# A change to a kernel

A Trainium2 kernel in raw Bass. Each change is traced through the code before it is run; then its result is given, and at the end why.

## The inputs

From the reference program:

~~~python
kernel_name = 'mk_gnn_preln_d1_gnn_r8_a946c1'
~~~

The reference program's inputs, by name, type and shape:

~~~text
x: float32 [12500, 256]
src: int32 [212500]
dst: int32 [212500]
L0_gnn_g0: float32 [256]
L0_gnn_b0: float32 [256]
L0_gnn_W1a: float32 [256, 256]
L0_gnn_b1a: float32 [256]
L0_gnn_g1: float32 [256]
L0_gnn_bt1: float32 [256]
L0_gnn_W1b: float32 [256, 256]
L0_gnn_b1b: float32 [256]
L0_gnn_W2a: float32 [256, 256]
L0_gnn_b2a: float32 [256]
L0_gnn_g2: float32 [256]
L0_gnn_bt2: float32 [256]
L0_gnn_W2b: float32 [256, 256]
L0_gnn_b2b: float32 [256]
~~~

## The kernel

This version passes the check below. Parts that the changes do not touch are left out, as marked.

~~~python
import math
from contextlib import ExitStack
import concourse.bass as bass
from concourse import mybir
P = 128
N = 12500
D = 256
E = 212500
KC = D // P
LN_EPS = 1e-5
BN_EPS = 1e-5
NB = (N + P - 1) // P
NPAD = NB * P
LAST = N - (NB - 1) * P
CH = 7
NCH = NB // CH
LB = NCH // 2
NPAIR = NB // 2
PB = 4
G = 8
GE = G * P
NG = (E + GE - 1) // GE
TAIL = E - (NG - 1) * GE
R = 4
RW = 272
# ... lines 26 to 40 stand in the diff
ACT = mybir.ActivationFunctionType
def build(nc, x, src, dst, g0, b0, W1a, b1a, g1, bt1, W1b, b1b, W2a, b2a, g2, bt2, W2b, b2b, out):
    tables = [nc.dram_tensor(f"node_rows_{i}", (NPAD, D), F32, kind="Internal").ap() for i in range(2)]
    layers = [(W1a, b1a, g1, bt1, W1b, b1b), (W2a, b2a, g2, bt2, W2b, b2b)]
    ctx = ExitStack()
    with ctx:
        def sb(name, shape, dt=F32):
            return ctx.enter_context(nc.sbuf_tensor(name, shape, dt))
        def pb(name, shape):
            return ctx.enter_context(nc.psum_tensor(name, shape, F32))
        def sem(name):
# ... lines 52 to 68 stand in the diff
        ident = sb("ident", [P, P])
        ones = sb("ones", [P, P])
# ... lines 71 to 88 stand in the diff
        is_general = sb("is_general", [1, 1], I32)
        w_a = [sb(f"w_a{i}", [P, KC, D]) for i in range(2)]
        w_b = [sb(f"w_b{i}", [P, KC, D]) for i in range(2)]
# ... lines 92 to 108 left out
        diag = sb("diag", [P, 2, KC, P])
        affine_rows = sb("affine_rows", [P, 2, D])
        agg_ps = [pb(f"agg_ps{i}", [P, 512]) for i in range(2)]
# ... lines 112 to 114 left out
        set_ps = pb("set_ps", [P, 512])
        pair_ps = tr_ps + mm_ps
        x_loaded = [sem(f"x_loaded{i}") for i in range(LB)]
        edges_loaded = sem("edges_loaded")
        consts_loaded = sem("consts_loaded")
        pool_consts = sem("pool_consts")
        pool_setup = sem("pool_setup")
        setup_done = sem("setup_done")
        setup_products = sem("setup_products")
        walk_ready = sem("walk_ready")
# ... lines 125 to 128 left out
        ln_rooted = sem("ln_rooted")
        bn_rooted = sem("bn_rooted")
# ... lines 131 to 137 stand in the diff
        sums_added = sem("sums_added")
        pairs_placed = sem("pairs_placed")
        pairs_done = sem("pairs_done")
        pairs_added = sem("pairs_added")
# ... lines 142 to 172 left out
        def x_slot(i):
            return rows[:, i * CH * D:(i + 1) * CH * D].rearrange("p (k f) -> p k f", f=D)
        def at(table, i):
# ... lines 176 to 229 stand in the diff
                sp.dma_start(bias_b[i][:, :], bb.partition_broadcast(P)).then_inc(consts_loaded, 16)
# ... lines 231 to 242 stand in the diff
            load_again(1)
            for c in range(NCH):
                sp.wait_ge(y_out, NB + (c + 1) * CH)
                if c < NCH - 1:
                    sp.dma_start(dram_chunk(out, c), chunk_of(c)).then_inc(out_stored, 16)
                if c < NCH - 3:
                    load_again(c + 2)
                if c == NCH - 3:
                    for dram, sbuf in short_chunk(x, x_slot(1)):
                        sp.dma_start(sbuf, dram).then_inc(x_again[1], 16)
            for dram, sbuf in short_chunk(out, chunk_of(NCH - 1)):
                sp.dma_start(dram, sbuf).then_inc(out_stored, 16)
# ... lines 255 to 261 stand in the diff
            pool.iota(part_col[:, :], [[1, 1]], base=0, channel_multiplier=1, allow_small_or_imprecise_dtypes=True)
            pool.iota(block_start[:, :], [[P, NB]], base=0, channel_multiplier=0, allow_small_or_imprecise_dtypes=True)
# ... lines 264 to 271 stand in the diff
                ins.then_inc(pool_setup, 1)
# ... lines 273 to 298 stand in the diff
                            bass.IndirectOffsetOnAxis(src_all[:, g * G + j:g * G + j + 1], 0)
# ... lines 300 to 313 stand in the diff
            for c in range(NC_G):
                pe.matmul(agg_ps[0][:, c * P:(c + 1) * P], ones[:, :], diag[:, 0, c, :], start=(c == 0), stop=False,
                          skip_group_check=True)
            for c in range(NC_G):
                mm = pe.matmul(agg_ps[0][0:1, D + c * P:D + (c + 1) * P], first_block[:, c:c + 1], ident[:, :],
                               start=False, stop=(c == NC_G - 1), skip_group_check=True)
# ... lines 320 to 330 stand in the diff
                    pe.wait_ge(pair_measured, q - PB + 1)
                for u in range(2):
                    for k in range(KC):
                        at_col = (k * 2 + u) * P
                        mm = pe.transpose(pair_ps[q % PB][:, at_col:at_col + P], half_block(2 * q + u, k), ident[:, :])
                mm.then_inc(transposed, 1)
            def affine_to_rows():
                pe.wait_ge(bn_step, BN + 1)
                for v in range(2):
                    for k in range(KC):
                        mm = pe.matmul(set_ps[:, (v * KC + k) * P:(v * KC + k + 1) * P], ones[:, :], diag[:, v, k, :],
                                       start=(v + k == 0), stop=(v + k == KC), skip_group_check=True)
                mm.then_inc(setup_products, 1)
# ... lines 344 to 355 stand in the diff
                        of = node_major[:, par, k * P:(k + 1) * P] if layer == 0 else half_block(b, k)
                        mm = pe.transpose(tr_ps[par][:, k * P:(k + 1) * P], of, ident[:, :])
                    mm.then_inc(sum_transposed, 1)
                def first_product(b, par):
                    pe.wait_ge(sum_taken, b + (layer * NB + 3))
                    pe.wait_ge(z_kept, b + (layer * NB + 1))
                    for o in range(KC):
                        for k in range(KC):
                            mm = pe.matmul(mm_ps[par][:, o * P:(o + 1) * P], w_a[layer][:, k, o * P:(o + 1) * P],
                                           feat_major[:, par, k, :], start=(o == 0 and k == 0),
                                           stop=(o == KC - 1 and k == KC - 1), skip_group_check=True)
                    mm.then_inc(z_done, 1)
                def sum_complete(b):
# ... lines 369 to 399 stand in the diff
                            pe.wait_ge(sum_ready, b + 1)
                        transpose_sum(b, b % 2)
# ... lines 402 to 420 left out
        def _(act):
# ... lines 422 to 426 left out
            def normalize(i, k):
# ... lines 428 to 432 left out
                ins.then_inc(h_ready, 1)
# ... lines 434 to 438 left out
                normalize(i, LB - 1)
# ... lines 440 to 449 stand in the diff
                             tr_ps[b % 2][:, 0:D]).then_inc(sum_taken, 1)
                def keep_z(b):
# ... lines 452 to 455 left out
                    ins.then_inc(z_kept, 1)
# ... lines 457 to 470 left out
        def _(dve):
# ... lines 472 to 513 left out
            done = 0
            def setup(ins):
# ... lines 516 to 566 stand in the diff
                for h in range(G // 4):
                    of = pair_ps[c * (G // 4) + h][:, :].rearrange("p (j g) -> p j g", g=P)
                    ins = dve.tensor_copy(to[:, h * 4:h * 4 + 4, :], of[:, :, 0:n])
            ins.then_inc(walk_ready, 1)
# ... lines 571 to 578 left out
            def scale_and_shift(which, gamma, beta):
# ... lines 580 to 595 left out
                dve.tensor_tensor(bn_shift[:, :], bn_shift[:, :], beta, ALU.add).then_inc(bn_step, 1)
                dve.wait_ge(bn_step, base + 4)
            def affine_rows_of_h():
# ... lines 599 to 601 left out
                for v, column in enumerate((bn_scale, bn_shift)):
# ... lines 603 to 609 stand in the diff
                dve.tensor_tensor(onehot[:, g % 2, :, :],
# ... lines 611 to 616 stand in the diff
                    place(layer, 1)
            def walk(layer):
                width = D + 1 if layer == 0 else D
# ... lines 620 to 626 stand in the diff
                                                 ALU.mult, ALU.add).then_inc(sums_added, 1)
                def hand_over(b, par):
                    dve.wait_ge(sum_transposed, b + 1)
                    dve.tensor_tensor(scaled[:, par, :], block_of(b), affine_rows[:, 0, :], ALU.mult).then_inc(sum_scaled, 1)
                    dve.wait_ge(sum_scaled, b + 1)
                    dve.scalar_tensor_tensor(node_major[:, par, :], affine_rows[:, 1, :], acc[:, bass.ds(b * DP + D, 1)],
                                             scaled[:, par, :], ALU.mult, ALU.add).then_inc(sum_ready, 1)
                def measure_kept(b):
# ... lines 635 to 645 stand in the diff
                                    hand_over(b, b % 2)
                        for b in BLOCKS_AFTER[g - 4] if g >= 4 else []:
# ... lines 648 to 653 stand in the diff
                                dve.scalar_tensor_tensor(
                                    onehot[:, j, :, :],
# ... lines 656 to 658 left out
                                    ALU.subtract, ALU.is_equal).then_inc(pairs_placed, 1)
# ... lines 660 to 716 left out
~~~

## The check

Each version is built for the chip and then run in the instruction-level simulator with its race detector on. The run must end, and the outputs must be finite and agree with the reference within bounds. A version can fail by a data race, a semaphore race, a deadlock, NaN or inf, wrong values, a read of memory that it has not written, or a refusal by the build. The simulator fills memory that was never written with NaN and refuses most reads of bytes that still belong to an earlier tile. The race detector takes semaphore waits and drains, with what follows from them, as order. Queue order serves between TensorE's matmuls and transposes, except in the row-tile case below; on another engine it does not order a compute instruction's write after an earlier compute instruction's read, whatever the distance. It also counts as data races, when nothing orders them, two engines on one PSUM bank and 32-partition quadrant, reads included; two matmuls from different row tiles of one tiling mode into one bank and quadrant; and two Pool instructions in which different Q7 cores both read or both write the same 16 partitions, the cores being counted from each operand's start partition. A wait on an engine's compute instruction covers its earlier compute instructions. Most reads of SBUF or PSUM bytes last written under another tensor's name are refused, padding included.

## Change 1, to the kernel above

~~~diff
--- before.py
+++ after.py
@@ -26,15 +26,34 @@
 DP = 260
 NALL = NG * NB
 NC_G = (NG + P - 1) // P
-SRC_CUTS = (0, 4 * R, 16 * R, 32 * R, NG)
-PAD_DST = NPAD + 8 * P
 FAR = 1.0e6
+PLAIN = 24
+FIRST = PLAIN * GE
+STEP = 64
+STRIDE = GE + STEP
+REACH = 95
+WIN = STRIDE + 2 * REACH
+SHIFTS = 8
+NGR = 197
 NODES_PER_GROUP = GE * N / E
-SLACK = 128.0
-BLOCK_END = [min(NG - 1, math.ceil((P * (b + 1) + SLACK) / NODES_PER_GROUP) - 1) for b in range(NB)]
-BLOCKS_AFTER = [[b for b in range(NB) if BLOCK_END[b] == g] for g in range(NG)]
-assert NB % (2 * CH) == 0 and NG % R == 0 and TAIL < GE and NG < NC_G * P
-assert len(BLOCKS_AFTER[NG - 1]) == 2 and max(len(x) for x in BLOCKS_AFTER[:NG - 1]) == 1
+FIRST_NODE = FIRST * N / E
+NODE_TOL = 32
+BASE_MAX = float(N - 100)
+LEAST = [max(STEP * (g - PLAIN) + FIRST_NODE - NODE_TOL - REACH, g * NODES_PER_GROUP - P) for g in range(NGR)]
+MOST = [LEAST[g] + 2 * NODE_TOL + 2 ** SHIFTS for g in range(NGR)]
+BLOCK_END = [max(g for g in range(NGR) if LEAST[g] < P * (b + 1)) for b in range(NB)]
+BLOCKS_AFTER = [[b for b in range(NB) if BLOCK_END[b] == g] for g in range(NGR)]
+BLOCKS_REACHED = [min(NB, int(MOST[g] // P) + 2) for g in range(NGR)]
+SLOT = [g % R if g < NGR else R - 2 + (g - NGR) % 2 for g in range(NG)]
+SLOT_BEFORE = [max([h for h in range(g) if SLOT[h] == SLOT[g]], default=None) for g in range(NG)]
+QUADS = NGR // R
+PREP_GROUPS = [(max(PLAIN, c * P), min(NGR, (c + 1) * P)) for c in range(NC_G)]
+PREP_STAGES = SHIFTS + 8
+PREP_AT = [{i + 2: i for i in range(PREP_STAGES)}, {2 * i + 40: i for i in range(PREP_STAGES)}]
+assert NB % (2 * CH) == 0 and TAIL < GE and NG < NC_G * P
+assert E - N + FIRST_NODE + NODE_TOL <= NGR * GE and STEP + 2 * REACH < 2 ** SHIFTS
+assert len(BLOCKS_AFTER[NGR - 1]) == 2 and max(len(x) for x in BLOCKS_AFTER[:NGR - 1]) == 1
+assert max(PREP_AT[0]) < PLAIN - R and max(PREP_AT[1]) < P - R
 F32 = mybir.dt.float32
 I32 = mybir.dt.int32
 ALU = mybir.AluOpType
@@ -52,17 +71,33 @@
             return ctx.enter_context(nc.semaphore(name))
         acc = sb("acc", [P, (NB + 1) * DP])
         rows = sb("rows", [P, R * G * RW])
+        def ring_rows(i, width):
+            at = i * NC_G * (GE + 1)
+            return rows[:, at:at + NC_G * width].rearrange("p (c e) -> p c e", e=width)
+        dst_full = ring_rows(0, GE + 1)
+        dst_given = dst_full[:, :, 0:GE]
+        node_steps, src_rows, src_above = [ring_rows(i, GE) for i in range(1, 4)]
         edge_ints = sb("edge_ints", [P, NC_G * GE], I32)
-        dst_int = edge_ints[:, :].rearrange("p (c e) -> p c e", e=GE)
+        src_int = edge_ints[:, :].rearrange("p (c e) -> p c e", e=GE)
         src_all = edge_ints[:, 0:NG * G]
+        window_ints = sb("window_ints", [P, NC_G * (GE + 1)], I32)
+        dst_int = window_ints[:, :].rearrange("p (c e) -> p c e", e=GE + 1)
         dst_all = sb("dst_all", [P, NG * G])
         work = sb("work", [P, 2 * NC_G * GE])
         dst_rows = work[:, 0:NC_G * GE].rearrange("p (c e) -> p c e", e=GE)
         edge_tmp = work[:, NC_G * GE:2 * NC_G * GE].rearrange("p (c e) -> p c e", e=GE)
         node_major = work[:, 0:2 * D].rearrange("p (u f) -> p u f", f=D)
-        feat_major = work[:, 2 * D:(2 + CH) * D].rearrange("p (u k f) -> p u k f", k=KC, f=P)
-        pre_relu = work[:, (2 + CH) * D:(4 + CH) * D].rearrange("p (u f) -> p u f", f=D)
-        scaled = work[:, (4 + CH) * D:(6 + CH) * D].rearrange("p (u f) -> p u f", f=D)
+        scaled = work[:, 2 * D:4 * D].rearrange("p (u f) -> p u f", f=D)
+        feat_major = work[:, 4 * D:(4 + CH) * D].rearrange("p (u k f) -> p u k f", k=KC, f=P)
+        pre_relu = work[:, (4 + CH) * D:(6 + CH) * D].rearrange("p (u f) -> p u f", f=D)
+        WIN_DST, WIN_TMP = 6 * D, 6 * D + WIN + 1
+        work_ints = work[:, :].bitcast(I32)
+        win_dst = work_ints[:, WIN_DST:WIN_DST + WIN + 1]
+        win_tmp = work_ints[:, WIN_TMP:WIN_TMP + WIN]
+        win_src = window_ints[:, 0:WIN]
+        group_dst = work[:, WIN_DST:WIN_DST + GE]
+        group_tmp = work[:, WIN_TMP:WIN_TMP + GE]
+        group_src = window_ints[:, :].bitcast(F32)[:, 0:GE]
         onehot = sb("onehot", [P, 2, G, P])
         iota_row = sb("iota_row", [P, P])
         part_col = sb("part_col", [P, 1])
@@ -71,18 +106,24 @@
         block_start = sb("block_start", [P, NB])
         block_starts_next = sb("block_starts_next", [P, NB - 1])
         group_no = sb("group_no", [P, NC_G])
-        passed = sb("passed", [P, NC_G, NB - 1])
         first_block = sb("first_block", [P, NC_G])
         first_lane = sb("first_lane", [P, NC_G])
-        least_dst = sb("least_dst", [P, NC_G])
-        group_span = sb("group_span", [P, NC_G, 2])
+        first_node = sb("first_node", [P, 1], I32)
+        first_node_col = sb("first_node_col", [P, 1])
+        window_ends = sb("window_ends", [P, NC_G, 2], I32)
+        ends_above = sb("ends_above", [P, NC_G, 2])
+        node_line = sb("node_line", [P, 5, NC_G])
+        window_base = sb("window_base", [P, NC_G])
+        offset_col = sb("offset_col", [P, 3])
+        regular = sb("regular", [P, 1])
+        self_scale = sb("self_scale", [P, NB])
+        self_tmp = sb("self_tmp", [P, NB])
         checks = sb("checks", [P, 8])
         check_sum = sb("check_sum", [P, 8])
         faults = sb("faults", [P, 1])
         keep = sb("keep", [P, 1])
         fold_from = sb("fold_from", [P, 1])
         group_base = sb("group_base", [P, NC_G])
-        shift = sb("shift", [P, 2, P])
         in_first = sb("in_first", [P, NG])
         in_second = sb("in_second", [P, NG])
         group_col = sb("group_col", [1, NG], I32)
@@ -131,7 +172,16 @@
         ln_ready = sem("ln_ready")
         h_ready = sem("h_ready")
         table_stored = sem("table_stored")
-        src_loaded = [sem(f"src_loaded{i}") for i in range(len(SRC_CUTS) - 1)]
+        src_transposed = sem("src_transposed")
+        src_ready = sem("src_ready")
+        src_plain = sem("src_plain")
+        windows_loaded = sem("windows_loaded")
+        windows_free = sem("windows_free")
+        prep_step = sem("prep_step")
+        prep_ready = sem("prep_ready")
+        prep_products = sem("prep_products")
+        self_ready = sem("self_ready")
+        self_added = sem("self_added")
         slot_landed = [sem(f"slot_landed{i}") for i in range(R)]
         onehot_ready = sem("onehot_ready")
         groups_done = sem("groups_done")
@@ -176,54 +226,55 @@
             return table[0:1, bass.ds(i, 1)]
         def tile_of(slot, t, width):
             return rows[:, (slot * G + t) * RW:(slot * G + t) * RW + width]
-        TAIL_DMAS = (TAIL // G > 0) + (TAIL % G > 0)
-        EDGE_DMAS = NC_G + 1
+        EDGE_DMAS = 2 * (NC_G + 1) + 1 + 4
+        WINDOW_DMAS = (4, 4)
         CONST_DMAS = 6 + 8
         BN = 4
-        POOL_LOADED = 5
+        POOL_LOADED = 4
         POOL_SETUP = 7
-        SETUP_CHECKED = 9
+        SETUP_CHECKED = 19
         SETUP_LANES = SETUP_CHECKED + 3 + NC_G
-        SETUP_FOLDED = SETUP_LANES + 3 + NC_G + 2
+        SETUP_FOLDED = SETUP_LANES + 4 + NC_G + 2
+        PREP_ROUNDS = 5
         def landed(layer, g):
-            return (layer * (NG // R) + g // R + 1) * (16 * G)
+            before = layer * SLOT.count(SLOT[g]) + SLOT[0:g].count(SLOT[g])
+            return (before + 1) * (16 * G)
+        def edge_rows(of, at, step, n, width):
+            return bass.AP(of.tensor, of.offset + at, [[step, n], [1, width]])
         block = ctx.enter_context(nc.Block())
         @block.sync
         def _(sp):
             for c in range(LB):
                 sp.dma_start(chunk_of(c), dram_chunk(x, c)).then_inc(x_loaded[c], 16)
             sp.wait_ge(pool_consts, 1)
+            for of, to, width in ((dst, dst_int, GE + 1), (src, src_int, GE)):
+                for c in range(NC_G):
+                    n = min(P, NG - 1 - c * P)
+                    sp.dma_start(to[0:n, c, 0:width], edge_rows(of, c * P * GE, GE, n, width)).then_inc(edges_loaded, 16)
+                last = (NG - 1) % P
+                sp.dma_start(to[last:last + 1, NC_G - 1, 0:TAIL], edge_rows(of, (NG - 1) * GE, GE, 1, TAIL)
+                             ).then_inc(edges_loaded, 16)
+            sp.dma_start(first_node[:, :], dst[FIRST:FIRST + 1].partition_broadcast(P)).then_inc(edges_loaded, 16)
+            def ends_of(at, step, n, apart, count):
+                return bass.AP(dst.tensor, dst.offset + at, [[step, n], [apart, count]])
+            low, rest = FIRST - REACH, P - PLAIN
+            full = NGR - 1 - P
+            for to, of in ((window_ends[0:PLAIN, 0, :], ends_of(0, GE, PLAIN, GE - 1, 2)),
+                           (window_ends[PLAIN:P, 0, :], ends_of(low, STRIDE, rest, WIN - 1, 2)),
+                           (window_ends[0:full, 1, :], ends_of(low + rest * STRIDE, STRIDE, full, WIN - 1, 2)),
+                           (window_ends[full:full + 1, 1, 0:1], ends_of(low + (rest + full) * STRIDE, STRIDE, 1, 1, 1))):
+                sp.dma_start(to, of, allow_slow_non_contiguous=True).then_inc(edges_loaded, 16)
             for c in range(LB - 1):
                 sp.wait_ge(x_loaded[c], 16)
                 sp.dma_start(chunk_of(LB + c), dram_chunk(x, LB + c)).then_inc(x_loaded[c], 16)
             sp.wait_ge(x_loaded[LB - 1], 16)
             for dram, sbuf in short_chunk(x, chunk_of(NCH - 1)):
                 sp.dma_start(sbuf, dram).then_inc(x_loaded[LB - 1], 16)
-            for c in range(NC_G):
-                n = min(P, NG - 1 - c * P)
-                sp.dma_start(dst_int[0:n, c, :], dst[c * P * GE:(c * P + n) * GE].rearrange("(g e) -> g e", e=GE)
-                             ).then_inc(edges_loaded, 16)
-            last = (NG - 1) % P
-            sp.dma_start(dst_int[last:last + 1, NC_G - 1, 0:TAIL], dst[(NG - 1) * GE:E].rearrange("(g e) -> g e", g=1)
-                         ).then_inc(edges_loaded, 16)
-            def load_src(piece):
-                g0, g1 = SRC_CUTS[piece], min(SRC_CUTS[piece + 1], NG - 1)
-                sp.dma_start(src_all[:, g0 * G:g1 * G].rearrange("p (g j) -> p g j", j=G),
-                             src[g0 * GE:g1 * GE].rearrange("(g p j) -> p g j", p=P, j=G)).then_inc(src_loaded[piece], 16)
-            def load_src_tail():
-                full, q, r = (NG - 1) * GE, TAIL // G, TAIL % G
-                last = src_all[:, (NG - 1) * G:NG * G]
-                if q:
-                    sp.dma_start(last[0:q, :], src[full:full + q * G].rearrange("(p j) -> p j", j=G)).then_inc(src_loaded[-1], 16)
-                if r:
-                    sp.dma_start(last[q:q + 1, 0:r], src[full + q * G:E].rearrange("(p j) -> p j", p=1)).then_inc(src_loaded[-1], 16)
             def store_rows(t, c, done, count):
                 sp.wait_ge(done, count)
                 sp.dma_start(dram_chunk(tables[t], c), chunk_of(c)).then_inc(table_stored, 16)
             for c in range(NCH):
                 store_rows(0, c, h_ready, c + 1)
-            sp.wait_ge(pool_setup, POOL_SETUP)
-            load_src(0)
             for i, (wa, _, _, _, wb, bb) in enumerate(layers):
                 sp.dma_start(w_a[i][:, :, :], wa.rearrange("(k p) f -> p k f", p=P)).then_inc(consts_loaded, 16)
                 sp.dma_start(w_b[i][:, :, :], wb.rearrange("(k p) f -> p k f", p=P)).then_inc(consts_loaded, 16)
@@ -231,12 +282,20 @@
             for i, v in enumerate((g0, b0, b1a, g1, bt1, b2a, g2, bt2)):
                 sp.dma_start(vec[:, i, :], v.rearrange("(k p) -> p k", p=P),
                              allow_slow_non_contiguous=True).then_inc(consts_loaded, 16)
-            for piece in range(1, len(SRC_CUTS) - 1):
-                load_src(piece)
-            load_src_tail()
+            sp.wait_ge(walk_ready, 1)
+            for of, to, width in ((dst, win_dst, WIN + 1), (src, win_src, WIN)):
+                sp.dma_start(to[0:PLAIN, 0:width], edge_rows(of, 0, STRIDE, PLAIN, width)).then_inc(windows_loaded, 16)
+                sp.dma_start(to[PLAIN:P, 0:width], edge_rows(of, low, STRIDE, rest, width)).then_inc(windows_loaded, 16)
+            sp.wait_ge(windows_free, 1)
+            for of, to, width in ((dst, win_dst, WIN + 1), (src, win_src, WIN)):
+                at_row = low + rest * STRIDE
+                sp.dma_start(to[0:full, 0:width], edge_rows(of, at_row, STRIDE, full, width)).then_inc(windows_loaded, 16)
+                at_row += full * STRIDE
+                sp.dma_start(to[full:full + 1, 0:E - at_row], edge_rows(of, at_row, STRIDE, 1, E - at_row)
+                             ).then_inc(windows_loaded, 16)
             for c in range(NCH):
                 store_rows(1, c, y_out, (c + 1) * CH)
-            sp.wait_ge(groups_done, 2 * NG)
+            sp.wait_ge(groups_done, NG + NGR)
             def load_again(c):
                 sp.dma_start(x_slot(c % 2), dram_chunk(x, c)).then_inc(x_again[c % 2], 16)
             load_again(0)
@@ -255,7 +314,9 @@
             sp.wait_ge(out_stored, 16 * (NCH + 1))
         @block.gpsimd
         def _(pool):
-            pool.memset(dst_int[:, NC_G - 1, :], PAD_DST)
+            pool.memset(dst_int[:, NC_G - 1, :], N)
+            pool.memset(src_int[:, NC_G - 1, :], 0)
+            pool.memset(window_ends[:, :, :], N)
             pool.memset(block_of(NB), 0.0)
             pool.memset(block_of(NB - 1), 0.0).then_inc(pool_consts, 1)
             pool.iota(iota_row[:, :], [[1, P]], base=0, channel_multiplier=0, allow_small_or_imprecise_dtypes=True)
@@ -264,8 +325,7 @@
             pool.iota(group_no[:, :], [[P, NC_G]], base=0, channel_multiplier=1, allow_small_or_imprecise_dtypes=True)
             pool.memset(checks[:, :], 0.0)
             pool.memset(ones[:, :], 1.0)
-            pool.memset(acc[:, :].rearrange("p (b f) -> p b f", f=DP)[:, :, D:D + 1], 1.0)
-            pool.memset(rows[:, :].rearrange("p (t w) -> p t w", w=RW)[:, :, D:D + 1], 1.0).then_inc(pool_consts, 1)
+            pool.memset(acc[:, :].rearrange("p (b f) -> p b f", f=DP)[:, :, D:D + 1], 1.0).then_inc(pool_consts, 1)
             done = 0
             def setup(ins):
                 nonlocal done
@@ -273,26 +333,33 @@
                 done += 1
             pool.wait_ge(pool_consts, 2)
             setup(pool.tensor_scalar(ident[:, :], iota_row[:, :], part_col[:, 0:1], None, ALU.is_equal))
-            setup(pool.tensor_scalar(shift[:, 0, :], iota_row[:, :], 1.0, part_col[:, 0:1], ALU.add, ALU.is_equal))
-            setup(pool.tensor_scalar(shift[:, 1, :], iota_row[:, :], part_col[:, 0:1], float(P - 1), ALU.subtract, ALU.is_equal))
             setup(pool.tensor_scalar(block_starts_next[:, :], block_start[:, 0:NB - 1], float(P), None, ALU.add))
             pool.wait_ge(edges_loaded, 16 * EDGE_DMAS)
-            setup(pool.tensor_copy(dst_rows, dst_int[:, :, :]))
+            setup(pool.tensor_copy(dst_full, dst_int[:, :, :]))
+            setup(pool.tensor_copy(src_rows, src_int[:, :, :]))
             assert done == POOL_LOADED
             pool.wait_ge(pool_setup, done)
-            setup(pool.memset(src_all[:, (NG - 1) * G:NG * G], 0))
-            setup(pool.tensor_tensor(edge_tmp[:, :, 0:GE - 1], dst_rows[:, :, 0:GE - 1], dst_rows[:, :, 1:GE], ALU.subtract))
+            setup(pool.tensor_tensor(node_steps, dst_given, dst_full[:, :, 1:GE + 1], ALU.subtract))
+            setup(pool.tensor_tensor(src_above, src_rows, dst_given, ALU.subtract))
+            pool.wait_ge(pool_setup, done)
+            setup(pool.tensor_tensor(dst_rows, node_steps, node_steps, ALU.mult))
             assert done == POOL_SETUP
+            pool.wait_ge(setup_done, SETUP_CHECKED)
+            pool.wait_ge(src_ready, 1)
+            pool.memset(rows[:, :].rearrange("p (t w) -> p t w", w=RW)[:, :, D:D + 1], 1.0).then_inc(pool_consts, 1)
+            pool.wait_ge(pool_consts, 3)
             def gather(layer):
                 pool.wait_ge(table_stored, 16 * NCH * (layer + 1))
                 for g in range(NG):
-                    slot = g % R
-                    if layer == 0 and g in SRC_CUTS:
-                        piece = SRC_CUTS.index(g)
-                        last = piece == len(SRC_CUTS) - 2
-                        pool.wait_ge(src_loaded[piece], 16 * (1 + (TAIL_DMAS if last else 0)))
-                    if g >= R:
-                        pool.wait_ge(groups_done, layer * NG + g - R + 1)
+                    slot, before = SLOT[g], SLOT_BEFORE[g]
+                    if layer == 0 and g in (PLAIN, P):
+                        pool.wait_ge(src_plain, 1 if g == PLAIN else 2)
+                    if before is not None:
+                        pool.wait_ge(groups_done, layer * NG + before + 1)
+                        if before >= NGR:
+                            pool.wait_ge(slot_landed[slot], landed(layer, before))
+                    elif layer and slot >= R - 2:
+                        pool.wait_ge(slot_landed[slot], landed(0, max(h for h in range(NG) if SLOT[h] == slot)))
                     for j in range(G):
                         pool.indirect_dma_start(
                             tile_of(slot, j, D), None, tables[layer][:, :],
@@ -300,14 +367,20 @@
                         ).then_inc(slot_landed[slot], 16)
             gather(0)
             gather(1)
+            for slot in range(R - 2, R):
+                pool.wait_ge(slot_landed[slot], landed(1, max(h for h in range(NG) if SLOT[h] == slot)))
         @block.tensor
         def _(pe):
             pe.sem_inc(y_done, CH)
             pe.sem_inc(sum_transposed, 2)
             pe.wait_ge(pool_setup, POOL_LOADED)
-            pe.matmul(set_ps[:, 0:NC_G], shift[:, 0, :], dst_rows[:, :, 0], start=True, stop=False, skip_group_check=True)
-            pe.matmul(set_ps[:, 0:NC_G - 1], shift[:, 1, :], dst_rows[:, 1:NC_G, 0], start=False, stop=True,
-                      skip_group_check=True).then_inc(setup_products, 1)
+            def tiles_to_columns(rows_of):
+                for c in range(NC_G):
+                    for j in range(G):
+                        bank = pair_ps[c * (G // 4) + j // 4]
+                        mm = pe.transpose(bank[:, (j % 4) * P:(j % 4 + 1) * P], rows_of[:, c, j * P:(j + 1) * P], ident[:, :])
+                return mm
+            tiles_to_columns(src_rows).then_inc(src_transposed, 1)
             pe.wait_ge(setup_done, SETUP_CHECKED)
             pe.matmul(agg_ps[1][:, 0:8], ones[:, :], checks[:, :], start=True, stop=True).then_inc(setup_products, 1)
             pe.wait_ge(setup_done, SETUP_LANES)
@@ -320,11 +393,8 @@
             mm.then_inc(setup_products, 1)
             pe.matmul(lane_ps[:, 0:P], ones[:, :], diag[:, 1, 0, :], start=True, stop=True).then_inc(setup_products, 1)
             pe.wait_ge(setup_done, SETUP_FOLDED)
-            for c in range(NC_G):
-                for j in range(G):
-                    bank = pair_ps[c * (G // 4) + j // 4]
-                    mm = pe.transpose(bank[:, (j % 4) * P:(j % 4 + 1) * P], dst_rows[:, c, j:GE:G], ident[:, :])
-            mm.then_inc(setup_products, 1)
+            pe.wait_ge(src_ready, 1)
+            tiles_to_columns(dst_rows).then_inc(setup_products, 1)
             def transpose_pair(q):
                 pe.wait_ge(h_ready, (2 * q + 1) // CH + 1)
                 if q >= PB:
@@ -344,12 +414,24 @@
             def walk(layer):
                 width = D + 1 if layer == 0 else D
                 def sum_group(g):
-                    pe.wait_ge(onehot_ready, layer * NG + g + 1)
+                    pe.wait_ge(onehot_ready, layer * NGR + g + 1)
                     pe.wait_ge(slot_landed[g % R], landed(layer, g))
                     for t in range(G):
                         mm = pe.matmul(agg_ps[g % 2][:, 0:width], onehot[:, g % 2, t, :], tile_of(g % R, t, width),
                                        start=(t == 0), stop=(t == G - 1))
                     mm.then_inc(groups_done, 1)
+                def prep_product(c, i):
+                    pe.wait_ge(prep_ready, c * (PREP_ROUNDS + 1) + i + 1)
+                    if i == 0:
+                        pe.matmul(set_ps[:, 0:P], ones[:, :], diag[:, 0, c, :], start=True, stop=False, skip_group_check=True)
+                        mm = pe.matmul(set_ps[0:1, P:2 * P], first_block[:, c:c + 1], ident[:, :], start=False, stop=True,
+                                       skip_group_check=True)
+                    else:
+                        of = group_dst if i < 3 else group_src
+                        for j in range(4):
+                            first = ((i - 1) % 2 * 4 + j) * P
+                            mm = pe.transpose(set_ps[:, j * P:(j + 1) * P], of[:, first:first + P], ident[:, :])
+                    mm.then_inc(prep_products, 1)
                 def transpose_sum(b, par):
                     pe.wait_ge(sum_taken, b + (layer * NB + 1))
                     for k in range(KC):
@@ -369,31 +451,44 @@
                     if layer == 0:
                         pe.wait_ge(sum_ready, b + 1)
                     else:
-                        pe.wait_ge(sums_added, 2 * (layer * NG + BLOCK_END[b] + 1))
+                        pe.wait_ge(sums_added, 2 * (layer * NGR + BLOCK_END[b] + 1))
                 with pe.If(pe.value_load(is_general[0:1, 0:1], min_val=0, max_val=1) == 0):
-                    for g in range(NG + 2):
-                        if g < NG:
+                    for g in range(NGR + 2):
+                        if g < NGR:
                             sum_group(g)
+                        for c in range(NC_G if layer == 0 else 0):
+                            i = PREP_AT[c].get(g, 0) - (PREP_STAGES - PREP_ROUNDS)
+                            if i >= 0:
+                                prep_product(c, i)
                         for b in BLOCKS_AFTER[g - 2] if g >= 2 else []:
                             first_product(b, b % 2)
-                        for b in BLOCKS_AFTER[g - 1] if 1 <= g <= NG else []:
+                        for b in BLOCKS_AFTER[g - 1] if 1 <= g <= NGR else []:
                             sum_complete(b)
                             transpose_sum(b, b % 2)
+                    pe.sem_inc(groups_done, NG - NGR)
                 with pe.If(pe.value_load(is_general[0:1, 0:1], min_val=0, max_val=1) == 1):
-                    with pe.Fori(0, NG // R) as q:
+                    def sum_pair(n, slot, j, count):
+                        pe.wait_ge(pairs_added, n + 1)
+                        pe.wait_ge(pairs_placed, n + 1)
+                        pe.wait_ge(slot_landed[slot], count)
+                        for t in range(G):
+                            mm = pe.matmul(agg_ps[j][:, 0:width], onehot[:, j, t, :], tile_of(slot, t, width),
+                                           start=(t == 0), stop=(t == G - 1))
+                        mm.then_inc(pairs_done, 1)
+                    with pe.Fori(0, QUADS) as q:
                         for slot in range(R):
                             with pe.Fori(0, NB // 2) as i:
                                 for j in range(2):
-                                    n = q * (R * NB) + i * 2 + (layer * NALL + slot * NB + j)
-                                    pe.wait_ge(pairs_added, n + 1)
-                                    pe.wait_ge(pairs_placed, n + 1)
-                                    pe.wait_ge(slot_landed[slot], q * (16 * G) + landed(layer, 0))
-                                    for t in range(G):
-                                        mm = pe.matmul(agg_ps[j][:, 0:width], onehot[:, j, t, :], tile_of(slot, t, width),
-                                                       start=(t == 0), stop=(t == G - 1))
-                                    mm.then_inc(pairs_done, 1)
+                                    sum_pair(q * (R * NB) + i * 2 + (layer * NALL + slot * NB + j), slot, j,
+                                             q * (16 * G) + landed(layer, slot))
                             pe.wait_ge(pairs_done, q * (R * NB) + (layer * NALL + (slot + 1) * NB))
                             pe.sem_inc(groups_done, 1)
+                    for g in range(QUADS * R, NG):
+                        with pe.Fori(0, NB // 2) as i:
+                            for j in range(2):
+                                sum_pair(i * 2 + (layer * NALL + g * NB + j), SLOT[g], j, landed(layer, g))
+                        pe.wait_ge(pairs_done, layer * NALL + (g + 1) * NB)
+                        pe.sem_inc(groups_done, 1)
                     pe.wait_ge(pairs_added, (layer + 1) * NALL + 2)
                     for b in range(NB):
                         if layer == 0:
@@ -440,10 +535,28 @@
             def bn_root_of(which):
                 act.wait_ge(bn_step, which * BN + (which > 0) + 2)
                 act.activation(bn_root[:, :], bn_var[:, :], ACT.Sqrt).then_inc(bn_rooted, 1)
+            act.wait_ge(src_transposed, 1)
+            for c in range(NC_G):
+                n = min(P, NG - c * P)
+                to = src_all[:, c * P * G:(c * P + n) * G].rearrange("p (g j) -> p j g", j=G)
+                for h in range(G // 4):
+                    of = pair_ps[c * (G // 4) + h][:, :].rearrange("p (j g) -> p j g", g=P)
+                    ins = act.copy(to[:, h * 4:h * 4 + 4, :], of[:, :, 0:n])
+            ins.then_inc(src_ready, 1)
             act.wait_ge(consts_loaded, 16 * CONST_DMAS)
             bn_root_of(0)
+            def add_self(layer):
+                width = D + 1 if layer == 0 else D
+                act.wait_ge(self_ready, 2)
+                act.wait_ge(table_stored, 16 * NCH * (layer + 1))
+                for b in range(NB):
+                    if layer == 0:
+                        act.wait_ge(transposed, b // 2 + 1)
+                    to = acc[:, b * DP:b * DP + width]
+                    act.activation(to, to, ACT.Identity, scale=self_scale[:, b:b + 1]).then_inc(self_added, 1)
             def dense(layer):
                 bias_a = vec[:, 2 + 3 * layer, :]
+                add_self(layer)
                 def take_sum(b):
                     act.wait_ge(sum_transposed, layer * NB + b + 3)
                     act.copy(feat_major[:, b % 2, :, :].rearrange("p k f -> p (k f)"),
@@ -516,51 +629,67 @@
                 nonlocal done
                 ins.then_inc(setup_done, 1)
                 done += 1
-            first_dst = dst_rows[:, :, 0]
+            first_dst = dst_given[:, :, 0]
             dve.wait_ge(pool_setup, POOL_SETUP)
             for c in range(NC_G):
-                setup(dve.tensor_scalar(passed[:, c, :], block_starts_next[:, :], dst_rows[:, c, 0:1], 0.0,
+                setup(dve.tensor_scalar(edge_tmp[:, c, 0:NB - 1], block_starts_next[:, :], dst_given[:, c, 0:1], 0.0,
                                         ALU.is_le, ALU.add, accum_out=first_block[:, c:c + 1]))
+            setup(dve.tensor_scalar(first_node_col[:, :], first_node[:, :], 0.0, None, ALU.add))
+            setup(dve.tensor_scalar(offset_col[:, 0:1], first_node[:, :], float(-STEP * PLAIN - REACH), None, ALU.add))
+            setup(dve.tensor_scalar(offset_col[:, 1:2], first_node[:, :], -FIRST_NODE, None, ALU.add))
+            setup(dve.tensor_scalar(node_line[:, 0, :], group_no[:, :], float(NG - 1), NODES_PER_GROUP, ALU.min, ALU.mult))
+            dve.wait_ge(setup_done, done)
+            setup(dve.scalar_tensor_tensor(edge_tmp[:, :, :], src_above, 0.0, node_steps, ALU.is_equal, ALU.mult))
+            dve.wait_ge(setup_done, done)
+            setup(dve.scalar_tensor_tensor(edge_tmp[:, :, :], edge_tmp[:, :, :], 0.0, dst_rows[:, :, :], ALU.add, ALU.add,
+                                           accum_out=checks[:, 0:1]))
+            setup(dve.tensor_scalar(node_line[:, 1, :], node_line[:, 0, :], float(-P), None, ALU.add))
+            setup(dve.tensor_scalar(node_line[:, 2, :], group_no[:, :], float(STEP), offset_col[:, 0:1], ALU.mult, ALU.add))
+            setup(dve.tensor_tensor(offset_col[:, 2:3], offset_col[:, 1:2], offset_col[:, 1:2], ALU.mult))
+            dve.wait_ge(setup_done, done)
+            setup(dve.scalar_tensor_tensor(window_base[:, :], node_line[:, 2, :], BASE_MAX, node_line[:, 1, :], ALU.min, ALU.max))
+            setup(dve.tensor_scalar(checks[:, 7:8], offset_col[:, 2:3], float(NODE_TOL * NODE_TOL), None, ALU.is_gt))
+            dve.wait_ge(setup_done, done)
             for c in range(NC_G):
-                setup(dve.tensor_scalar(group_span[:, c, :], dst_rows[:, c, TAIL - 1:GE:GE - TAIL], dst_rows[:, c, 0:1],
-                                        float(P) - 0.5, ALU.subtract, ALU.is_gt))
-            setup(dve.tensor_scalar(least_dst[:, :], group_no[:, :], NODES_PER_GROUP, 0.5 - SLACK, ALU.mult, ALU.add))
-            dve.wait_ge(setup_products, 1)
-            setup(dve.tensor_tensor(edge_tmp[:, :, GE - 1], dst_rows[:, :, GE - 1], set_ps[:, 0:NC_G], ALU.subtract))
-            dve.wait_ge(setup_done, done)
-            setup(dve.tensor_scalar(edge_tmp[:, :, :], edge_tmp[:, :, :], 0.0, 0.0, ALU.is_gt, ALU.add,
-                                    accum_out=checks[:, 0:1]))
-            setup(dve.scalar_tensor_tensor(checks[:, 1:5].rearrange("p (c e) -> p c e", e=2),
-                                           dst_rows[:, :, TAIL - 1:GE:GE - TAIL], float(N) - 0.5, group_span[:, :, :],
-                                           ALU.is_lt, ALU.mult))
-            setup(dve.scalar_tensor_tensor(checks[:, 5:7], least_dst[:, :], float(NPAD), first_dst, ALU.min, ALU.is_gt))
+                setup(dve.tensor_scalar(ends_above[:, c, :], window_ends[:, c, :], window_base[:, c:c + 1], None, ALU.subtract))
+            dve.wait_ge(setup_done, done)
+            setup(dve.tensor_scalar(checks[:, 1:3], ends_above[:, :, 0], 0.0, None, ALU.is_lt))
+            setup(dve.tensor_scalar(checks[:, 3:5], ends_above[:, :, 1], float(2 ** SHIFTS - 1), None, ALU.is_gt))
+            setup(dve.tensor_tensor(node_line[:, 3, :], ends_above[:, :, 1], ends_above[:, :, 0], ALU.subtract))
+            dve.wait_ge(setup_done, done)
+            setup(dve.tensor_scalar(checks[:, 5:7], node_line[:, 3, :], float(P) - 0.5, None, ALU.is_gt))
             assert done == SETUP_CHECKED
             setup(dve.scalar_tensor_tensor(first_lane[:, :], first_block[:, :], -float(P), first_dst, ALU.mult, ALU.add))
-            dve.wait_ge(setup_products, 2)
+            dve.wait_ge(setup_products, 1)
             setup(dve.tensor_scalar(check_sum[:, :], agg_ps[1][:, 0:8], 0.0, 0.0, ALU.add, ALU.add, accum_out=faults[:, 0:1]))
             setup(dve.tensor_scalar(diag[:, 1, 0, :], iota_row[:, :], 1.0 / P, None, ALU.mult))
             dve.wait_ge(setup_done, done)
             for c in range(NC_G):
                 setup(dve.tensor_scalar(diag[:, 0, c, :], ident[:, :], first_lane[:, c:c + 1], None, ALU.mult))
             assert done == SETUP_LANES
-            dve.tensor_scalar(is_general[:, :], faults[0:1, :], 1.5, None, ALU.is_gt)
-            setup(dve.tensor_scalar(keep[:, :], faults[:, :], 1.5, float(P), ALU.is_lt, ALU.mult))
+            dve.tensor_scalar(is_general[:, :], faults[0:1, :], 0.5, None, ALU.is_gt)
+            setup(dve.tensor_scalar(keep[:, :], faults[:, :], 0.5, float(P), ALU.is_lt, ALU.mult))
+            setup(dve.tensor_scalar(regular[:, :], faults[:, :], 0.5, None, ALU.is_lt))
             dve.wait_ge(setup_done, done)
             setup(dve.tensor_scalar(fold_from[:, :], keep[:, :], (P - FAR) / P, FAR, ALU.mult, ALU.add))
             setup(dve.tensor_scalar(group_base[:, :], first_block[:, :], keep[:, 0:1], None, ALU.mult))
             dve.wait_ge(setup_done, done)
             for c in range(NC_G):
-                setup(dve.tensor_scalar(dst_rows[:, c, :], dst_rows[:, c, :], group_base[:, c:c + 1], None, ALU.subtract))
+                setup(dve.tensor_scalar(dst_rows[:, c, :], dst_given[:, c, :], group_base[:, c:c + 1], None, ALU.subtract))
             dve.wait_ge(setup_done, done)
             setup(dve.tensor_scalar(edge_tmp[:, :, :], dst_rows[:, :, :], fold_from[:, 0:1], float(P), ALU.is_ge, ALU.mult))
             dve.wait_ge(setup_done, done)
             setup(dve.tensor_tensor(dst_rows[:, :, :], dst_rows[:, :, :], edge_tmp[:, :, :], ALU.subtract))
             assert done == SETUP_FOLDED
-            dve.wait_ge(setup_products, 4)
+            dve.tensor_scalar(self_tmp[:, :], block_start[:, :], part_col[:, 0:1], first_node_col[:, 0:1], ALU.add, ALU.is_ge
+                              ).then_inc(self_ready, 1)
+            dve.wait_ge(self_ready, 1)
+            dve.tensor_scalar(self_scale[:, :], self_tmp[:, :], regular[:, 0:1], 1.0, ALU.mult, ALU.add).then_inc(self_ready, 1)
+            dve.wait_ge(setup_products, 3)
             dve.tensor_scalar(in_second[:, :], agg_ps[0][:, 0:NG], part_col[:, 0:1], None, ALU.is_gt)
             dve.tensor_scalar(in_first[:, :], agg_ps[0][:, 0:NG], part_col[:, 0:1], None, ALU.is_le)
             dve.tensor_scalar(group_col[:, :], agg_ps[0][0:1, D:D + NG], float(DP), None, ALU.mult)
-            dve.wait_ge(setup_products, 5)
+            dve.wait_ge(setup_products, 4)
             for c in range(NC_G):
                 n = min(P, NG - c * P)
                 to = dst_all[:, c * P * G:(c * P + n) * G].rearrange("p (g j) -> p j g", j=G)
@@ -603,7 +732,7 @@
                     for k in range(KC):
                         ins = dve.tensor_scalar(diag[:, v, k, :], ident[:, :], column[:, k:k + 1], None, ALU.mult)
                 ins.then_inc(bn_step, 1)
-                dve.wait_ge(setup_products, 6)
+                dve.wait_ge(setup_products, 5)
                 dve.tensor_copy(affine_rows[:, :, :].rearrange("p v f -> p (v f)"), set_ps[:, :]).then_inc(setup_done, 1)
                 dve.wait_ge(setup_done, done + 1)
             def place(layer, g):
@@ -611,6 +740,84 @@
                                   dst_all[:, g * G:(g + 1) * G].unsqueeze(2).to_broadcast([P, G, P]),
                                   lane_ps[:, 0:P].unsqueeze(1).to_broadcast([P, G, P]),
                                   ALU.is_equal).then_inc(onehot_ready, 1)
+            steps = 0
+            def prep(c, stage):
+                lo, hi = PREP_GROUPS[c]
+                lanes = slice(lo - c * P, hi - c * P)
+                def step(ins):
+                    nonlocal steps
+                    ins.then_inc(prep_step, 1)
+                    steps += 1
+                def after():
+                    dve.wait_ge(prep_step, steps)
+                def tiles_from_columns(to, h):
+                    of = set_ps[:, :].rearrange("p (j g) -> p j g", g=P)[:, :, lanes]
+                    return dve.tensor_copy(to[:, lo * G:hi * G].rearrange("p (g j) -> p j g", j=G)[:, h * 4:h * 4 + 4, :], of)
+                if stage == 0:
+                    dve.wait_ge(windows_loaded, 16 * sum(WINDOW_DMAS[0:c + 1]))
+                    step(dve.tensor_scalar(win_tmp, win_dst[:, 0:WIN], window_base[:, c:c + 1], None, ALU.subtract))
+                    after()
+                    step(dve.scalar_tensor_tensor(win_src, win_src, float(2 ** SHIFTS), win_tmp, ALU.mult, ALU.add))
+                    after()
+                    step(dve.tensor_tensor(win_tmp, win_dst[:, 0:WIN], win_dst[:, 1:WIN + 1], ALU.is_equal))
+                    after()
+                    step(dve.tensor_tensor(win_src, win_src, win_tmp, ALU.mult))
+                elif stage <= SHIFTS:
+                    bit = stage - 1
+                    by = 2 ** bit
+                    moved, kept = win_dst[:, 0:WIN], win_src
+                    after()
+                    step(dve.tensor_scalar(moved, kept, 31 - bit, 31, ALU.logical_shift_left, ALU.arith_shift_right))
+                    after()
+                    step(dve.tensor_tensor(moved, moved, kept, ALU.bitwise_and))
+                    after()
+                    step(dve.tensor_tensor(kept, kept, moved, ALU.bitwise_xor))
+                    after()
+                    step(dve.tensor_tensor(kept[:, 0:WIN - by], kept[:, 0:WIN - by], moved[:, by:WIN], ALU.bitwise_or))
+                elif stage == SHIFTS + 1:
+                    tmp = win_tmp[:, 0:GE]
+                    after()
+                    step(dve.tensor_scalar(tmp, win_src[:, 0:GE], 2 ** SHIFTS - 1, None, ALU.bitwise_and))
+                    after()
+                    step(dve.tensor_scalar(group_dst, tmp, window_base[:, c:c + 1], None, ALU.add))
+                    after()
+                    step(dve.tensor_scalar(tmp, win_src[:, 0:GE], SHIFTS, None, ALU.logical_shift_right))
+                    after()
+                    step(dve.tensor_copy(group_src, tmp))
+                elif stage == SHIFTS + 2:
+                    after()
+                    step(dve.tensor_scalar(group_tmp[:, 0:NB - 1], block_starts_next[:, :], group_dst[:, 0:1], 0.0,
+                                           ALU.is_le, ALU.add, accum_out=first_block[:, c:c + 1]))
+                    after()
+                    step(dve.scalar_tensor_tensor(first_lane[:, c:c + 1], first_block[:, c:c + 1], -float(P), group_dst[:, 0:1],
+                                                  ALU.mult, ALU.add))
+                    step(dve.tensor_scalar(group_base[:, c:c + 1], first_block[:, c:c + 1], float(P), None, ALU.mult))
+                    after()
+                    step(dve.tensor_scalar(diag[:, 0, c, :], ident[:, :], first_lane[:, c:c + 1], None, ALU.mult))
+                    step(dve.tensor_scalar(group_dst, group_dst, group_base[:, c:c + 1], None, ALU.subtract))
+                    after()
+                    step(dve.tensor_scalar(group_tmp, group_dst, float(P), float(P), ALU.is_ge, ALU.mult))
+                    after()
+                    dve.tensor_tensor(group_dst, group_dst, group_tmp, ALU.subtract).then_inc(prep_ready, 1)
+                else:
+                    i = stage - (SHIFTS + 3)
+                    dve.wait_ge(prep_products, c * PREP_ROUNDS + i + 1)
+                    if i == 0:
+                        dve.tensor_scalar(in_second[:, lo:hi], set_ps[:, lanes], part_col[:, 0:1], None, ALU.is_gt)
+                        dve.tensor_scalar(in_first[:, lo:hi], set_ps[:, lanes], part_col[:, 0:1], None, ALU.is_le)
+                        ins = dve.tensor_scalar(group_col[:, lo:hi], set_ps[0:1, P + lanes.start:P + lanes.stop], float(DP), None,
+                                                ALU.mult)
+                    elif i < 3:
+                        ins = tiles_from_columns(dst_all[:, :], i - 1)
+                    else:
+                        ins = tiles_from_columns(src_all, i - 3)
+                    ins.then_inc(prep_ready, 1)
+                    if i == PREP_ROUNDS - 1:
+                        dve.wait_ge(prep_ready, (c + 1) * (PREP_ROUNDS + 1))
+                        dve.sem_inc(src_plain, 1)
+                        if c == 0:
+                            dve.memset(win_dst, N)
+                            dve.memset(win_src, 0).then_inc(windows_free, 1)
             def begin_walk(layer):
                 with dve.If(dve.value_load(is_general[0:1, 0:1], min_val=0, max_val=1) == 0):
                     place(layer, 0)
@@ -620,7 +827,8 @@
                 def add_group(g):
                     col = dve.value_load(at(group_col, g), min_val=0, max_val=(NB - 1) * DP)
                     dve.wait_ge(groups_done, layer * NG + g + 1)
-                    dve.wait_ge(sums_added, 2 * (layer * NG + g))
+                    dve.wait_ge(sums_added, 2 * (layer * NGR + g))
+                    dve.wait_ge(self_added, layer * NB + BLOCKS_REACHED[g])
                     for of, lanes in ((col, in_first), (col + DP, in_second)):
                         to = acc[:, bass.ds(of, width)]
                         dve.scalar_tensor_tensor(to, agg_ps[g % 2][:, 0:width], lanes[:, g:g + 1], to,
@@ -635,11 +843,14 @@
                     dve.wait_ge(z_kept, b + (layer * NB + 3))
                     return measure(lambda k: half_block(b, k), b)
                 with dve.If(dve.value_load(is_general[0:1, 0:1], min_val=0, max_val=1) == 0):
-                    for g in range(NG + 4):
-                        if g < NG:
+                    for g in range(NGR + 4):
+                        if g < NGR:
                             add_group(g)
-                            if g + 2 < NG:
+                            if g + 2 < NGR:
                                 place(layer, g + 2)
+                            for c in range(NC_G if layer == 0 else 0):
+                                if g in PREP_AT[c]:
+                                    prep(c, PREP_AT[c][g])
                             if layer == 0:
                                 for b in BLOCKS_AFTER[g]:
                                     dve.wait_ge(sums_added, 2 * (g + 1))
@@ -648,6 +859,11 @@
                             if b < NB - 1:
                                 measure_kept(b)
                 with dve.If(dve.value_load(is_general[0:1, 0:1], min_val=0, max_val=1) == 1):
+                    dve.wait_ge(self_added, (layer + 1) * NB)
+                    if layer == 0:
+                        dve.sem_inc(windows_free, 1)
+                        dve.sem_inc(src_plain, NC_G)
+                        dve.wait_ge(windows_loaded, 16 * sum(WINDOW_DMAS))
                     with dve.Fori(0, NG) as g:
                         with dve.Fori(0, NB // 2) as i:
                             for j in range(2):
~~~

### Trace

1. Hunks in order.
 - Constants: NG=208, TAIL=532, NGR=197, WIN=1278; SRC_CUTS goes; SLOT, PREP_AT and BLOCKS_REACHED come.
 - Buffers: `dst_full`, `node_steps`, `src_rows`, `src_above` become views of `rows`; `src_int` is a view of `edge_ints`; `window_ints` is new; `work` is re-cut.
 - Small tensors: window ends, node lines, `regular`, `self_scale`.
 - Semaphores: src_loaded goes; src_transposed, src_ready, src_plain, windows_*, prep_*, self_* come.
 - SP: both edge arrays, window ends and two window loads.
 - Pool: new memsets, two copies, three tensor ops, a later memset of the ones column of `rows`, gathers by SLOT.
 - PE: source transposes, four setup products, prep products, general-path pairs.
 - ACT: `src_all` evacuation and `add_self`.
 - DVE: new checks, fold from `dst_given`, prep stages, self_added waits.

2. Extents of the ring views. `at = i * NC_G * (GE + 1)` = 0, 2050, 4100, 6150. The last view ends at 6150+2048 = 8198, and `rows` holds 4*8*272 = 8704. They fit. `dst_full` is columns 0 to 2049; chunk 0 is 0..1024 and chunk 1 is 1025..2049.

3. Are all edge bytes written before Pool copies them? Chunk 0 rows 0..127 are loaded at full width 1025. Chunk 1 takes n = min(128, 79) = 79 rows, then row 79 gets 532 columns. Pool fills chunk 1 with N or 0 first, and SP waits pool_consts 1 on a later Pool memset. DMA count: 2*3 + 1 + 4 = 11, and EDGE_DMAS = 2*3+1+4 = 11. The reads are covered.

4. Setup counts. Pool has ident, block_starts_next and two copies = 4, then two subtractions and one square = 7. These match POOL_LOADED and POOL_SETUP. On DVE, up to the check: 2 + 4 = 6, then 7, then the accumulated check 8, node_line 1 and 2 and offset 11, window_base and checks 7 make 13, ends_above 15, three make 18, checks 5:7 make 19. SETUP_CHECKED is 19. Lanes: 3 + 2 give 24. Fold: keep, regular, fold_from, group_base = 4, two subtractions, then 2: 32. The last fold steps end at SETUP_FOLDED = 24+4+2+2 = 32. The asserts hold.

5. Source path. PE waits pool_setup 4, transposes `src_rows` into the pair banks, and increments src_transposed. ACT then copies into `src_all`, which lies over `src_int`. Pool's read of `src_int` is before pool_setup 4, so the overwrite is ordered. PE waits src_ready before reusing the same banks for `dst_rows`. That closes the bank hazard.

6. Who still uses the ring views when Pool turns `rows` back into gather tiles? The lines are `pool.wait_ge(setup_done, SETUP_CHECKED)`, `pool.wait_ge(src_ready, 1)`, then `pool.memset(rows[:, :].rearrange("p (t w) -> p t w", w=RW)[:, :, D:D + 1], 1.0)`. The memset writes columns 256, 528, 800, 1072, 1344, 1616, 1888 and on. Readers: PE of `src_rows` finishes before src_transposed, hence before src_ready. DVE's reads of `node_steps` and `src_above` are within the first 19 increments. What of `dst_given`?

7. DVE reads `dst_given` after 19 twice. `first_lane` reads `first_dst`, columns 0 and 1025; neither is of the form 256+272t, so the memset misses it. Then comes `setup(dve.tensor_scalar(dst_rows[:, c, :], dst_given[:, c, :], group_base[:, c:c + 1], None, ALU.subtract))`. It runs after setup_done has reached 28. For c=0 it reads columns 0..1023, which contain 256, 528 and 800; for c=1 it reads 1025..2048, which contain 1072, 1344, 1616 and 1888. Pool's write asks only for 19.

8. Could another chain order the fold before the memset? The remaining candidate is src_ready. It comes from ACT, which waits src_transposed (from PE after pool_setup 4) after its LayerNorm work. ACT's LayerNorm depends on DVE statistics, in lines left out before or after setup. If they stood after walk_ready, DVE would first need setup_products 4, which PE gives only after `pe.wait_ge(src_ready, 1)`, and src_ready would need those statistics: a cycle. The printed setup code holds no such work between count 19 and the fold. So with a run that proceeds, src_ready depends only on DVE work before setup and cannot cover the fold.

9. Could the opposite order hold, memset before the fold? DVE waits between 19 and the fold are setup_products 1 and setup_done. The product comes from PE after setup_done 19; PE waits nothing from Pool's memset. pool_consts 3 is awaited on Pool alone in the printed lines. Neither direction is ordered. If the memset came first, dst values in seven columns would be 1.0, so that order would be damaging too. The engines are independent processors ("Trainium Architecture" of the Trainium skill says unsynced access to the same memory is a hazard), so the two accesses stand open.

10. The gathers behind that memset: they wait table_stored 224, which comes from h_ready, again ACT LayerNorm work. By the same argument that does not wait for the fold, so gather DMA writes into slots 0 (columns 0..2175) also meet the `dst_given` read unordered.

11. Remaining places. Windows: `win_dst` starts at 1536 and has 1279 columns, to 2814; `win_tmp` runs 2815..4092 within 4096. `node_major` and `scaled` end at 1024, `feat_major` begins at 1024 and its two used halves end at 1536, so early dense work misses the window region. `pre_relu` begins at (4+7)*256 = 2816 and serves the left-out code; its use during layer 0 cannot be settled from the printed lines. SP loads windows only after walk_ready, when dst_rows transposes have been consumed. PREP: chunk 0 stages at g=2..17, chunk 1 at 40..70 even; src_plain is given at 17, before group 24's gather is needed. No cycle there: gathers for groups 24 on need src_plain at DVE group 17, and groups up to 23 are free of it.

12. Space. acc 102960, rows 34816, work 16384, edge and window ints 16392, dst_all 6656, onehot 8192 and weights 8192 are 193592 bytes; the other printed tensors bring it to roughly 205 thousand, against about 208 KiB usable. No refusal is visible.

13. Weighing. The fold's read of `dst_given` against Pool's memset of `rows` is unordered on every schedule, in setup, before any output. A detector that accepts only semaphore waits and drains, with what follows from them, as order between these two accesses should report it first. The forecast is a data race on `rows`.

Verdict before the run: it fails with a data race (chance of passing: 6 in 100).

### Result

The version failed with a data race.

~~~text
RaceCondition: Single-core race (core 0)
READ(rows) without proper synchronization with prior op WRITE(rows) which is Pool instruction #25, but this READ is only synchronized with Pool instructions through #24.
Prior Instruction I-239 :  PL Memset wait:S[src_ready]>=1 out=[dt.float32@rows_set+256:[[8704, 128], [272, 32]]] mode=Const constant=1065353216  update:S[pool_consts]++1
Current Instruction I-23381 : DVE TensorScalarPtr wait:S[setup_done]>=28 out=[dt.float32@work_set:[[4096, 128], [1, 1024]]] in=[dt.float32@rows_set:[[8704, 128], [1, 1024]], dt.float32@group_base_set:[[2, 128], [1, 1]]] op0=AluOpType.subtract reverse0=False op1=AluOpType.bypass reverse1=False apply_transpose=False is_tensor_scalar_addr=False is_scalar_tensor_tensor=False is_tensor_tensor_scan=False negate_second_output=False  update:S[setup_done]++1
~~~

## Trying a fix

Step 7 found it: I-239 is Pool's ones-column memset, and I-23381, waiting setup_done 28, is the chunk 0 fold from `dst_given`. The repair must make Pool wait for that fold's completion; one Pool wait covers both chunks and the gathers of step 10.

~~~diff
--- before.py
+++ after.py
@@ -345,5 +345,5 @@
             setup(pool.tensor_tensor(dst_rows, node_steps, node_steps, ALU.mult))
             assert done == POOL_SETUP
-            pool.wait_ge(setup_done, SETUP_CHECKED)
+            pool.wait_ge(setup_done, SETUP_FOLDED)
             pool.wait_ge(src_ready, 1)
             pool.memset(rows[:, :].rearrange("p (t w) -> p t w", w=RW)[:, :, D:D + 1], 1.0).then_inc(pool_consts, 1)
~~~

Both folds have completed at setup_done 30, and Pool now waits for 32, so the memset and the gathers behind it follow every read of `dst_given`. No printed DVE wait before 32 needs the memset or a gather, so no cycle appears, and no space is added. The main risk is a second fault in the prep stages or against left-out lines, such as `pre_relu` over `win_tmp`, which this early stop hid. Chance of passing: 72 in 100.

The patched version passed the check.

The pass confirms that this wait closes the reported hazard and that the run ends; the patched version was not run on a chip. The patch cures the fault. It asks for slightly more order than needed: the fold reads end at 30, while 31 and 32 touch no view of `rows`. The forecast's `pre_relu` risk rested on left-out lines; no fault appeared there.

## Why change 1 failed

The deciding rule is in the Trainium skill, "Trainium Architecture": engines run in parallel, and unsynchronised access to the same memory is a hazard. Before the change the destinations were staged in `work`, while Pool wrote the ones column of `rows` during its constants, so the fold and that write shared no bytes. A chip could give wrong values: when the memset wins, the destinations in the seven columns of step 7 become 1.0 before the group base is subtracted, and groups 0 to 23 keep what follows from them even on the regular path.

The trace in hindsight. The forecast was right. Steps 7 and 9 decided it: the first found the pair and the second showed that no printed wait puts the memset before the fold. The failing run had the memset, which waits for src_ready, execute ahead of the fold, so src_ready did not cover that read; step 8 could only argue this, because ACT's LayerNorm waits and DVE's statistics are left out. Step 10's gather conflict rests on the same left-out lines and was not reported; in the patched version the wait for 32 precedes the gathers. Step 11 leaves `pre_relu` open on left-out code, and step 12's total near 205 thousand is an estimate; the reported run shows that the build accepted the kernel.

To carry over. When staging views share a buffer that another engine later reinitialises, list every read through every view and check that the writer's waits, directly or through a chain, cover the last overlapping read, not merely the end of an earlier phase.
